# A change to a kernel

A Trainium2 kernel in raw Bass. Each change is traced through the code before it is run; then its result is given, and at the end why.

## The inputs

The reference program's inputs, by name, type and shape:

~~~text
x: float32 [1, 128, 256]
ctx_1024: float32 [1, 12544, 256]
mask_SxS2_ik0: int32 [128, 12544]
mask_BxSxS2_ff0: float32 [1, 128, 12544]
L0_xattn_W: float32 [256, 512]
L0_xattn_b: float32 [256]
L0_attn_ln_g: float32 [256]
L0_attn_ln_b: float32 [256]
L0_attn_W_qkv: float32 [256, 768]
L0_attn_b_qkv: float32 [768]
L0_attn_W_gate: float32 [256, 256]
L0_attn_b_gate: float32 [256]
L0_attn_W_proj: float32 [256, 256]
L0_attn_b_proj: float32 [256]
L0_ffn_Wg: float32 [8, 256]
L0_ffn_W1: float32 [8, 704, 256]
L0_ffn_W2: float32 [8, 704, 256]
L0_ffn_W3: float32 [8, 256, 704]
L1_xattn_w_sim: float32 [768]
L1_xattn_b_sim: float32 [1]
L1_xattn_W_qv: float32 [1024, 256]
L1_xattn_b_qv: float32 [256]
L1_attn_Wk: float32 [256, 256]
L1_attn_Wq: float32 [256, 256]
L1_attn_Wv: float32 [256, 256]
L1_attn_Wu: float32 [256, 256]
L1_attn_kln_w: float32 [16]
L1_attn_kln_b: float32 [16]
L1_attn_qln_w: float32 [16]
L1_attn_qln_b: float32 [16]
L1_ffn_ln_gamma: float32 [256]
L1_ffn_ln_beta: float32 [256]
L1_ffn_fc1_q: int32 [256, 1024]
L1_ffn_fc1_scales: float32 [2, 1024]
L1_ffn_fc1_bias: float32 [1024]
L1_ffn_fc2_q: int32 [1024, 256]
L1_ffn_fc2_scales: float32 [8, 256]
L1_ffn_fc2_bias: float32 [256]
L2_xattn_Wq: float32 [256, 256]
L2_xattn_bq: float32 [256]
L2_xattn_Wk: float32 [256, 256]
L2_xattn_bk: float32 [256]
L2_xattn_Wv: float32 [256, 256]
L2_xattn_bv: float32 [256]
L2_xattn_Wo: float32 [256, 256]
L2_xattn_bo: float32 [256]
L2_attn_Wq: float32 [256, 256]
L2_attn_Wk: float32 [256, 256]
L2_attn_Wv: float32 [256, 256]
L2_attn_Wo: float32 [256, 256]
L2_ffn_gate_w: float32 [8, 256]
L2_ffn_expert_bias: float32 [8]
L2_ffn_w_up: float32 [8, 1024, 256]
L2_ffn_w_down: float32 [8, 256, 1024]
L3_xattn_Wq: float32 [256, 256]
L3_xattn_Wk: float32 [256, 256]
L3_xattn_Wv: float32 [256, 256]
L3_xattn_Wo: float32 [256, 256]
L3_attn_q: float32 [256]
L3_attn_k: float32 [256]
L3_attn_log_decay: float32 [16]
L3_attn_norm_weight: float32 [256]
L3_attn_o_w: float32 [256, 256]
L3_ffn_gate_w: float32 [8, 256]
L3_ffn_wi_gate: float32 [8, 1024, 256]
L3_ffn_wi_up: float32 [8, 1024, 256]
L3_ffn_wo: float32 [8, 256, 1024]
~~~

## The kernel

This version passes the check below. Parts that the changes do not touch are left out, as marked.

~~~python
from contextlib import ExitStack
import numpy as np
import concourse.bass as bass
import concourse.mybir as mybir
F32 = mybir.dt.float32
F32R = mybir.dt.float32r
I32 = mybir.dt.int32
ALU = mybir.AluOpType
ACT = mybir.ActivationFunctionType
X = mybir.AxisListType.X
P = 128
D = 256
# ... lines 13 to 61 left out
    for layer in layers:
        add(layer, **(NORM if layer != "L3a" else {"dve": ["var", "xn"], "pool": ["rstd"]}))
        if layer == "L0x":
            add(layer, dve=["mean"], pe=["out"])
        elif layer == "L0a":
            add(layer, **NORM2)
            add(layer, pe=["gate_ps", "qkv_ps", "qkT_ps", "A", "num_ps", "out"],
                dve=["g", "qk", "qpar", *[f"AT{b}" for b in range(4)], "oT"], act=["sig"])
        elif layer == "L2a":
            add(layer, pe=["qkv_ps", "qkT_ps", "A", "num_ps", "out"],
                dve=["neg", "qk", "qpar", *[f"AT{b}" for b in range(4)], "oT"], act=["elu"])
        elif layer == "L1a":
            add(layer, pe=["qkv_ps", "qkT_ps", "S", *[f"turned{b}" for b in range(4)], "num_ps", "out"],
                dve=["var2", "qk", "qpar", *[f"sm{b}" for b in range(4)], "oT", "w"],
                act=["std2", "p0", "p1", "pT0", "p2", "pT1", "p3", "pT2", "pT3"])
        elif layer == "L3a":
            add(layer, pe=["oT_ps", "sum_ps", "out"], dve=["oT", "sq", "var2"], pool=["rstd2"])
        elif layer == "L1x":
            add(layer, dve=["A", "AT", "fold", "m", "max", "gmax", "bat", "f2", "total", "f0", "f1", "f1T"],
                pe=["AT_ps", "fold_ps", "m_ps", "hc_ps", "f2T_ps", "total_ps", "f0T_ps", "f1T_ps", "out"],
                pool=["gmax"], act=["bat", "f2T", "f0T"])
        elif layer == "L1f":
            add(layer, **NORM2)
            add(layer, pe=["z_ps0", "z_ps1", "yT_ps0", "yT_ps1", "out"], dve=["z0", "z1", "yT0"],
                act=["y0", "y1", "yT1"])
        elif layer in ("L2x", "L3x"):
            add(layer, pe=["q_ps", "qT_ps"], dve=["q", "q4"])
            if layer == "L3x":
                add(layer, dve=["ln", "decays"], act=[f"decay{n}" for n in range(NP)])
            add(layer, **TAIL)
        elif layer == "L0f":
            add(layer, pe=["logit"], dve=["weights"])
        elif layer == "L2f":
            add(layer, pe=["logit"], dve=["abs", "logit", "weights", "onep", "var3"], act=["prob", "e", "ln1p"],
                pool=["rstd3"])
        elif layer == "L3f":
            add(layer, pe=["logit", "pos", "tokens", "back"], dve=["logit", "onehot", "slots", "tokens", "weighted"],
                act=["prob", "tokens", "back"])
        add(layer, dve=["end"])
    return lists
TB = CH // P
PAIRS = NC * NP
KEY_UNITS = CH // (HC // 2)
VALUE_UNITS = TB // 2
TURNS = 2 * TB // 4
HR = P // 2
KEY_COPIES = 4
EARLY = 1
DECAYS_AT = 3 * NP
KEPT = {"L2x": [4, 0, 2, 2, 7, 2, 7], "L3x": [0] * 7}
DIRECT = {"L2x": 1, "L3x": 3}
LATE = [(0, 2), (0, 3), (6, 5), (6, 6)]
KEY_STEPS = [(hf, nb) for hf in range(KD) for nb in range(KEY_UNITS)]
VALUE_STEPS = {"L2x": {0: 2, 2: 3, 3: 4, 4: 5, 6: 6}, "L3x": {j: j for j in range(VALUE_UNITS)}}
RING = 3
# ... lines 117 to 124 stand in the diff
        self.kept = KEPT[layer]
        self.values = range(self.kept[0] + DIRECT[layer], VALUE_UNITS)
        units = [("K", 0, 0, nb) for nb in range(KEY_UNITS)] + [("V", 0, b) for b in self.values]
        units += [("K", 0, 1, nb) for nb in range(KEY_UNITS)]
        for m in range(PAIRS):
            at = 2 if self.values_of(m) else 3
            units += [("T", m, g) for g in range(at)] + [self.values_of(m)] + [("T", m, g) for g in range(at, TURNS)]
            if quad_turned(m) is not None:
                units.append(("O", quad_turned(m)))
            units.append(self.keys_of(m))
        units.append(("O", PAIRS // QUAD - 1))
        self.units = [u for u in units if u]
        self.at = {u: i for i, u in enumerate(self.units)}
# ... lines 138 to 144 stand in the diff
            return None
        return ("V", c + 1, self.steps[j])
    def keys_of(self, m):
# ... lines 148 to 154 stand in the diff
SPOTS = [u for u in HELD if u not in LATE]
FIRST_OUT = PASSING + AFTER[0:5]
HELD_AT = 4480
IN_ARENA = (NK - HELD_AT) // (2 * D)
IN_MASK = (CH - KD * D) // (2 * D)
IN_WIDE = 2
WIDE_AT = 3 * 4352
assert len(SPOTS) <= IN_ARENA + IN_MASK + IN_WIDE + 1
PLANS = {layer: Plan(layer) for layer in VALUE_STEPS}
def build(nc, a, layers=LAYERS):
    ctx = ExitStack()
    with ctx:
        def sb(name, shape, dt=F32):
            return ctx.enter_context(nc.sbuf_tensor(name, shape, dt))
        def sem(name):
            return ctx.enter_context(nc.semaphore(name))
        S4 = ctx.enter_context(nc.psum_tensor("S4", [P, 4, BANK], F32))
        T2 = ctx.enter_context(nc.psum_tensor("T2", [P, 2, BANK], F32))
        O2 = ctx.enter_context(nc.psum_tensor("O2", [P, 2, BANK], F32))
        S4f = S4[:, :, :].rearrange("p b n -> p (b n)")
        x = sb("x", [P, D])
        xn = sb("xn", [P, D])
        x2 = sb("x2", [P, D])
        xT = sb("xT", [P, KD, P])
        x2T = sb("x2T", [P, KD, P])
        consts = sb("consts", [P, sum(CONSTS.values())])
        slots = [max(sum(PACKS[n].values()) for n in LAYERS[i::2]) for i in range(2)]
        decays_at = sum(PACKS["L3a"][n] for n in ("proj", "log_decay", "norm"))
        assert decays_at + H * P <= slots[0]
        packs = [sb(f"packs{i}", [P, slots[i]]) for i in range(2)]
        packs1_used = max(sum(PACKS[n].values()) for n in ("L2a", "L3x", "L3f"))
        assert packs1_used + CH <= slots[1]
        arena_at = nc.sbuf_base
        arena = sb("arena", [P, NK])
        ctx_in = sb("ctx_in", [P, 2, KD, HC])
        sc = sb("sc", [P, 3, CH])
        pT_at = nc.sbuf_base
        pT2 = sb("pT", [P, 2 * CH])
        pT = pT2[:, 0:4 * BANK].rearrange("p (b n) -> p b n", b=4)
        o_sb = sb("o_sb", [P, BANK])
        mask_bias = sb("mask_bias", [P, CH])
        wide_at = nc.sbuf_base
        wide = sb("wide", [P, NP * CH])
        fb = wide[:, 0:2 * 3 * KD * 1024].rearrange("p (b n) -> p b n", b=2)
        work_at = nc.sbuf_base
        work = sb("work", [P, 1536])
        small = sb("small", [P, 512])
        q_par = [pT2[:, i * D:(i + 1) * D].rearrange("p (k n) -> p k n", k=KD) for i in range(2)]
        early_wv = mask_bias[:, 0:KD * D].rearrange("p (k n) -> p k n", k=KD)
        vv = arena[:, KD * CH:KD * CH + 2 * TB * D].rearrange("p (b t d) -> p b t d", b=2, t=TB)
        at = KD * CH + 2 * TB * D
        mask_in = arena[:, at:at + CH]
        assert at + CH <= NK
        keys_hl = nc.alloc_sbuf_tensor_at("keys_hl", [P, 2, CH], F32R, offset=arena_at)
        keys4 = nc.alloc_sbuf_tensor_at("keys4", [P, NP, CH], F32R, offset=wide_at)
# ... lines 210 to 257 left out
        at = 0
# ... lines 259 to 314 left out
        for layer in layers:
# ... lines 316 to 319 left out
            elif layer == "L1x":
                sems(layer, "ctx_in0", "ctx_in1", "ctx_in2", "ctx_in3", "s_ready", "s_taken", "p_ready", "nat_in0", "nat_in1", "nat_in2", "nat_in3", "moved", "lowered", "t_ready", "t_dve", "t_act",
                     "pv_ready")
            elif layer in ("L2x", "L3x"):
                sems(layer, "ctx_in0", "ctx_in1", "mask_in", "mask_taken", "up_taken", "keys_in00", "keys_in01",
                     "keys_in10", "keys_in11", "s_ready", "s_taken", "p_ready", "t_ready", "t_dve", "t_act", "pv_done", "o_taken",
# ... lines 326 to 329 left out
            elif layer == "L3f":
                sems(layer, *[f"{n}_in{b}" for n in ("up", "down") for b in range(4)], "g_ready", "act_done", "h_ready",
                     "t_ready", "t_dve", "t_act", "y_ready", "y_taken")
            elif layer in FF:
                sems(layer, *[f"{n}_in{b}" for n in ("up", "down") for b in range(HELD_BUFFERS[layer])], "g_ready",
                     "act_done", "h_ready", "t_act", "y_ready", "y_taken")
# ... lines 336 to 353 left out
        def _(sp):
# ... lines 355 to 402 left out
            for i, layer in enumerate(layers):
# ... lines 404 to 456 left out
                elif layer in ("L2x", "L3x"):
# ... lines 458 to 481 left out
                    def load_keys(c, hf, half):
                        sp.wait_ge(s["t_dve"], plan.emptied(("K", c, hf, 2 * half + 1)))
# ... lines 484 to 595 left out
        def _(pe):
# ... lines 597 to 697 left out
                done("pe", transposes(T2[:, 1], x2, KD), f"{layer}.x2T_ps")
            def tail(layer, wait):
                if layer == "L2x":
                    early("L3x", 0, S4[:, 0])
                else:
                    warm(S4[:, 0], wait)
                need(pe, "dve", f"{layer}.o")
                done("pe", transposes(T2[:, 1], x2, KD), f"{layer}.oT_ps")
                need(pe, "dve", f"{layer}.oT")
                done("pe", product(O2[:, 0, 0:D], oT, pk(layer, "proj", KD)), f"{layer}.out")
            def qkv(layer, src, wait):
                w = pk(layer, "qkv", KD)
                if layer == "L2a":
                    pe.wait_ge(L["L3x"]["early_taken"], 1)
                elif layer == "L0a":
                    pe.wait_ge(L["L0x"]["after_taken"], 3)
                product(S4[:, 0], src, w[:, :, 0:2 * D])
                done("pe", product(S4[:, 1, 0:D], src, w[:, :, 2 * D:3 * D]), f"{layer}.qkv_ps")
                if layer == "L0a":
                    after(3, T2[:, 1])
                    after(4, O2[:, 1])
                    after(5, S4[:, 3], 2)
                if layer == "L1a":
                    for b, bank in enumerate((T2[:, 1], O2[:, 0], O2[:, 1], T2[:, 1])):
                        early("L2x", b, bank, max(b - 2, 0))
                elif layer == "L2a":
                    early("L3x", 2, T2[:, 1])
                warm(S4[:, 2], wait)
                need(pe, "dve", f"{layer}.qk")
                done("pe", transposes(T2[:, 0], work, 2 * KD), f"{layer}.qkT_ps")
            def heads_products(layer, stage):
                for k in range(KD):
                    for odd in range(2):
                        for g in range(4):
                            own, s = slice(32 * g, 32 * g + 32), 2 * k + odd
                            kT, qT = halfT[own, k, :], q_par[odd][own, k, :]
                            last = mm(by_slot[:, s, g, :], *((qT, kT) if stage == "S" else (kT, qT)), start=True, stop=True)
                done("pe", last, f"{layer}.{stage}")
            def outputs(k, weights):
                for rows, of in ((0, v_par), (D, [ones16[:, 0:2 * DH], ones16[:, DH:3 * DH]])):
                    for odd in range(2):
                        for g in range(4):
                            at = k * P + 32 * g if rows == 0 else 0
                            last = mm(O2[32 * g:32 * g + 32, 1, rows + k * P:rows + (k + 1) * P],
                                      of[odd][:, at:at + 32], weights[:, 2 * k + odd, g, :],
                                      start=(odd == 0), stop=(odd == 1))
                return last
            def project(layer):
                need(pe, "dve", f"{layer}.oT")
                done("pe", product(O2[:, 0, 0:D], oT, pk(layer, "proj", KD)), f"{layer}.out")
            def cross(layer):
                s = L[layer]
                plan = PLANS[layer]
                wq, wk, wv = (pk(layer, n, KD) for n in ("wq", "wk", "wv"))
# ... lines 752 to 758 stand in the diff
                    bank_free(u)
                    for k in range(KD):
                        last = mm(ring(plan, u)[:, 0:HC // 2], wk[:, k, hf * P:(hf + 1) * P],
                                  ctx_in[:, nb // 2, k, (nb % 2) * (HC // 2):(nb % 2 + 1) * (HC // 2)],
                                  start=(k == 0), stop=(k == KD - 1))
                    last.then_inc(s["t_ready"], 1)
                def value_unit(c, b):
                    u = ("V", c, b)
                    pe.wait_ge(s[f"ctx_in{(2 * b + 1) // (TB // 2)}"], 16 * (c + 1))
                    bank_free(u)
                    for t in (2 * b, 2 * b + 1):
                        half, at = divmod(t, TB // 2)
                        for k in range(KD):
                            last = mm(ring(plan, u)[:, (t % 2) * D:(t % 2 + 1) * D], ctx_in[:, half, k, at * P:(at + 1) * P],
                                      wv[:, k, :], start=(k == 0), stop=(k == KD - 1))
                    last.then_inc(s["t_ready"], 1)
                def scores(m, half):
                    c, j = divmod(m, NP)
                    if j % (NP // 2) == 0:
                        pe.wait_ge(s[f"keys_in{j // (NP // 2)}{half}"], KEY_COPIES * 16 * (c + 1))
                    if m or half:
                        pe.wait_ge(s["s_taken"], 4 * m + 2 * half)
                    for n0, n1 in ((0, BANK), (BANK, HC)):
                        for i in range(2):
                            own = slice(HR * i, HR * (i + 1))
                            last = mm(S4f[:, i * 2 * BANK + n0:i * 2 * BANK + n1], q4[own, j, :],
                                      keys4[own, j, half * HC + n0:half * HC + n1], start=True, stop=True)
                    last.then_inc(s["s_ready"], 1)
                def turn(m, g):
                    u = ("T", m, g)
                    if g == 0:
                        pe.wait_ge(s["p_ready"], 2 * m + 1)
                    if 4 * g < TB <= 4 * g + 3:
                        pe.wait_ge(s["p_ready"], 2 * m + 2)
                    bank_free(u)
                    for t in range(4):
                        i, b = divmod(4 * g + t, TB)
                        last = nc.tensor.transpose(ring(plan, u)[:, t * P:(t + 1) * P],
                                                   weights_of(2 * m + i)[:, b * P:(b + 1) * P], ident)
                    last.then_inc(s["t_ready"], 1)
                def multiply(m):
                    c, j = divmod(m, NP)
                    if j == 0:
                        if c == EARLY:
                            pe.wait_ge(s["early_taken"], VALUE_UNITS)
                        else:
                            if plan.kept[c]:
                                pe.wait_ge(s["held_in"], 16 * sum(1 for k in plan.kept[0:c + 1] if k))
                            if plan.kept[c] < VALUE_UNITS:
                                pe.wait_ge(s["t_act"], plan.emptied(("V", c, VALUE_UNITS - 1)))
                    if m % QUAD == 0 and m:
# ... lines 810 to 819 stand in the diff
                            last = mm(O2[32 * g:32 * g + 32, 1, at:at + P], vv[:, c % 2, b, j * 32:(j + 1) * 32],
                                      pT2[:, t * P:(t + 1) * P], start=(n == 0), stop=(n == TB // 2 - 1))
                    last.then_inc(s["pv_done"], 1)
                def turn_quad(quad):
                    u = ("O", quad)
                    pe.wait_ge(s["o_taken"], quad + 1)
                    bank_free(u)
                    transposes(ring(plan, u), o_sb, 4).then_inc(s["t_ready"], 1)
                need(pe, "dve", f"{layer}.xT")
                for nb in range(KEY_UNITS):
                    key_unit(0, 0, nb)
                done("pe", product(O2[:, 1, 0:D], xT, wq), f"{layer}.q_ps")
                need(pe, "dve", f"{layer}.q")
                for half in range(2):
                    last = transposes(S4[:, half], work[:, BANK * (half + 1):BANK * (half + 2)], 4)
                done("pe", last, f"{layer}.qT_ps")
                for b in plan.values:
                    value_unit(0, b)
                need(pe, "dve", f"{layer}.q4")
                for half in range(2):
                    scores(0, half)
# ... lines 841 to 851 stand in the diff
                            scores(m + 1, 0)
                        turn(m, 1)
                    for g in range(2, 6):
                        turn(m, g)
                    if m + 1 < PAIRS:
                        scores(m + 1, 1)
                    turn(m, TURNS - 1)
                    if quad_turned(m) is not None:
                        turn_quad(quad_turned(m))
                    if plan.keys_of(m):
                        key_unit(*plan.keys_of(m)[1:])
                    multiply(m)
                turn_quad(PAIRS // QUAD - 1)
                tail(layer, 11)
            def dispatched(layer):
                s = L[layer]
                F = FF[layer]
                warm(S4[:, 0], 14)
                need(pe, "dve", f"{layer}.onehot")
                mm(O2[:, 1, 0:E], C["causal"], one0, start=True, stop=True)
                done("pe", mm(O2[:, 1, E:2 * E], C["causal"], one1, start=True, stop=True), f"{layer}.pos")
                warm(S4[:, 0], 10)
                need(pe, "dve", f"{layer}.slots")
                for k in range(KD):
                    last = mm(T2[:, k], xn[:, k * P:(k + 1) * P], place, start=True, stop=True)
                done("pe", last, f"{layer}.tokens")
                def up(p):
                    for j in range(2):
                        for i in range(2):
                            pe.wait_ge(s[f"up_in{(2 * p + i) % 4}"], 16 * (p // 2 + 1))
                        for n in range(2):
                            for k in range(KD):
                                for i in range(2):
                                    w = expert_up((2 * p + i) % 4).rearrange("p (j k n) -> p j k n", j=2, k=KD)
                                    at = (2 * p + i) * SLOTS
                                    last = mm(S4[i * SLOTS:(i + 1) * SLOTS, 2 * j + n], tokensT[:, k, at:at + SLOTS],
                                              w[:, j, k, n * BANK:(n + 1) * BANK], start=(k == 0), stop=(k == KD - 1))
                        last.then_inc(s["g_ready"], 1)
                def turn(p):
                    pe.wait_ge(s["h_ready"], p + 1)
                    for j in range(2):
                        transposes(T2[:, j], hid[:, j * BANK:(j + 1) * BANK], 4).then_inc(s["t_ready"], 1)
                def down(p):
                    for i in range(2):
                        pe.wait_ge(s[f"down_in{(2 * p + i) % 4}"], 16 * (p // 2 + 1))
                    pe.wait_ge(s["t_dve"], p + 1)
                    pe.wait_ge(s["t_act"], p + 1)
                    for t in range(E):
                        for i in range(2):
                            w = expert_down((2 * p + i) % 4).rearrange("p (t n) -> p t n", t=E)
                            last = mm(O2[i * SLOTS:(i + 1) * SLOTS, 0, 0:D], hidT[:, t, i * SLOTS:(i + 1) * SLOTS],
                                      w[:, t, :], start=(t == 0), stop=(t == E - 1))
                    last.then_inc(s["y_ready"], 1)
                def scatter(p):
                    pe.wait_ge(s["y_taken"], p + 1)
# ... lines 907 to 954 left out
            def dense(layer):
# ... lines 956 to 965 left out
                def down(e):
# ... lines 967 to 969 left out
                    pe.wait_ge(s["t_act"], e + 1)
# ... lines 971 to 1170 left out
        def _(act):
            def cross(layer):
                s = L[layer]
                plan = PLANS[layer]
                bias = pk(layer, "bk") if layer == "L2x" else None
                def key_unit(c, hf, nb):
                    u = ("K", c, hf, nb)
                    act.wait_ge(s["t_ready"], plan.at[u] + 1)
                    if nb % 2 == 0 and hf:
                        act.wait_ge(s[f"keys_in0{nb // 2}"], KEY_COPIES * 16 * (c + 1))
                    elif nb % 2 == 0 and c:
                        act.wait_ge(s[f"keys_in1{nb // 2}"], KEY_COPIES * 16 * c)
                    dst = keys_hl[:, 0, nb * (HC // 2):(nb + 1) * (HC // 2)]
                    src = ring(plan, u)[:, 0:HC // 2]
                    if bias is None:
                        ins = nc.scalar.activation(dst, src, ACT.Copy)
                    else:
                        ins = nc.scalar.activation(dst, src, ACT.Identity, bias=bias[:, hf:hf + 1])
                    ins.then_inc(s["up_taken"], 1)
                def value_unit(c, b):
                    u = ("V", c, b)
                    act.wait_ge(s["t_ready"], plan.at[u] + 1)
                    if c >= 2:
                        act.wait_ge(s["pv_done"], NP * (c - 1))
                    nc.scalar.activation(vv[:, c % 2, 2 * b:2 * b + 2, :].rearrange("p t n -> p (t n)"), ring(plan, u),
                                         ACT.Copy).then_inc(s["t_act"], 1)
                def take_turned(m, g):
                    u = ("T", m, g)
                    act.wait_ge(s["t_ready"], plan.at[u] + 1)
                    if m:
                        act.wait_ge(s["pv_done"], m)
                    nc.scalar.activation(pT2[:, g * BANK:(g + 1) * BANK], ring(plan, u), ACT.Copy).then_inc(s["t_act"], 1)
                def take_quad(quad):
                    act.wait_ge(s["pv_done"], QUAD * (quad + 1))
                    if quad:
                        act.wait_ge(s["t_ready"], plan.at["O", quad - 1] + 1)
                    nc.scalar.activation(o_sb[:, :], O2[:, 1, :], ACT.Copy).then_inc(s["o_taken"], 1)
                def soften(n):
                    c, h = divmod(n, H)
                    act.wait_ge(s["s_taken"], 4 * (n // 2) + 3 + n % 2)
                    nc.scalar.activation(weights_of(n), weights_of(n), ACT.Exp, bias=n_best[c % 2][:, h:h + 1],
                                         scale=-1.0, accum_out=l_new[c % 2][:, h:h + 1]).then_inc(s["p_ready"], 1)
                def decay(n):
                    if 1 <= n <= NP:
                        need(act, "dve", f"{layer}.ln")
                        for h in range(2 * n - 2, 2 * n):
                            last = nc.scalar.activation(decays[:, h, :], C["steps"], ACT.Exp, scale=lam[:, h:h + 1])
                        done("act", last, f"{layer}.decay{n - 1}")
                if bias is not None:
                    packed(act, layer)
                for nb in range(KEY_UNITS):
                    key_unit(0, 0, nb)
                for b in plan.values:
                    value_unit(0, b)
                for n in range(2):
                    for nb in (2 * n, 2 * n + 1):
# ... lines 1227 to 1232 stand in the diff
                    if quad_turned(m) is not None:
                        take_quad(quad_turned(m))
                    if plan.values_of(m):
# ... lines 1236 to 1242 stand in the diff
                        key_unit(*plan.keys_of(m)[1:])
                    if m + 1 < PAIRS:
                        soften(2 * m + 3)
                    if m % NP == NP - 2:
                        act.wait_ge(s["delta"], m // NP + 1)
                        nc.scalar.activation(alpha, alpha, ACT.Exp).then_inc(s["alpha"], 1)
                    if layer == "L3x" and m >= DECAYS_AT:
                        decay(m - DECAYS_AT)
                take_quad(PAIRS // QUAD - 1)
            def dispatched(layer):
                s = L[layer]
                need(act, "pe", f"{layer}.tokens")
                done("act", nc.scalar.activation(tokensT[:, 1], T2[:, 1], ACT.Copy), f"{layer}.tokens")
                for p in range(E // 2):
                    act.wait_ge(s["g_ready"], 2 * p + 1)
                    nc.scalar.activation(gated.rearrange("p (i n) -> p i n", i=2), S4[:, 0:2], ACT.Silu) \
                        .then_inc(s["act_done"], 1)
                    if p == 0:
                        need(act, "pe", f"{layer}.back")
                        done("act", nc.scalar.activation(backT, T2[:, 0], ACT.Copy), f"{layer}.back")
                    act.wait_ge(s["t_ready"], 2 * p + 2)
                    nc.scalar.activation(hidT[:, 4:8, :].rearrange("p t n -> p (t n)"), T2[:, 1], ACT.Copy) \
                        .then_inc(s["t_act"], 1)
            def gated_dense(layer):
                s = L[layer]
                for e in range(E):
                    act.wait_ge(s["g_ready"], 2 * e + 1)
                    if e:
                        act.wait_ge(s["h_ready"], e)
                    nc.scalar.activation(gated[:, 0:5 * P], S4f[:, 0:5 * P], ACT.Silu)
                    nc.scalar.activation(gated[0:HR, 5 * P:6 * P], S4f[0:HR, 5 * P:6 * P], ACT.Silu)
                    nc.scalar.activation(gated[0:HR, 6 * P:7 * P], S4f[HR:P, 5 * P:6 * P], ACT.Copy) \
                        .then_inc(s["act_done"], 1)
            def dense(layer):
                s = L[layer]
                for e in range(E):
                    b = e % 2
                    act.wait_ge(s["g_ready"], e + 1)
                    if e >= 2:
                        act.wait_ge(s["y_ready"], e - 1)
                    nc.scalar.activation(arena[:, b * 1024:(b + 1) * 1024].rearrange("p (i n) -> p i n", i=2),
                                         S4[:, 2 * b:2 * b + 2], ACT.Gelu).then_inc(s["t_act"], 1)
                need(act, "dve", f"{layer}.onep")
                done("act", nc.scalar.activation(head_b[:, 0:H], head_a[:, 0:H], ACT.Ln), f"{layer}.ln1p")
            def take_early(of, b, bank):
                s = L[of]
                act.wait_ge(s["early_ready"], b + 1)
                nc.scalar.activation(vv[:, EARLY % 2, 2 * b:2 * b + 2, :].rearrange("p t n -> p (t n)"), bank,
                                     ACT.Copy).then_inc(s["early_taken"], 1)
            def take_after(n, bank):
                act.wait_ge(L["L0x"]["after_ready"], n + 1)
                nc.scalar.activation(held(AFTER[n]), bank, ACT.Copy).then_inc(L["L0x"]["after_taken"], 1)
            for layer in layers:
                if layer == "L0x":
                    s = L[layer]
# ... lines 1298 to 1324 left out
                elif layer == "L1a":
# ... lines 1326 to 1335 left out
                    def take_turned(b):
                        need(act, "pe", f"{layer}.turned{b}")
                        done("act", nc.scalar.activation(matsT[:, b * BANK:(b + 1) * BANK], turned_in(b), ACT.Copy),
                             f"{layer}.pT{b}")
                    soft(0)
                    for b in range(1, 4):
                        soft(b)
                        take_turned(b - 1)
                    take_turned(3)
# ... lines 1345 to 1410 left out
        def _(dve):
# ... lines 1412 to 1476 left out
            def divide(layer, least):
                need(dve, "pe", f"{layer}.num_ps")
                denT_ps = O2[:, 1, D:2 * D].rearrange("p (k n) -> p k n", k=KD)
                if least is None:
# ... lines 1481 to 1498 left out
                link(V.tensor_tensor(eye_a, eye_a, C["before"], ALU.mult))
# ... lines 1500 to 1502 left out
            def softmax_gate(layer, bias):
                need(dve, "pe", f"{layer}.logit")
                if bias is None:
# ... lines 1506 to 1572 left out
            def cross(layer):
# ... lines 1574 to 1587 left out
                def take_turned(m, g):
                    u = ("T", m, g)
                    dve.wait_ge(s["t_ready"], plan.at[u] + 1)
                    if m:
                        dve.wait_ge(s["pv_done"], m)
                    V.tensor_copy(pT2[:, g * BANK:(g + 1) * BANK], ring(plan, u)).then_inc(s["t_dve"], 1)
# ... lines 1594 to 1602 left out
                def take_scores(n, i):
                    c, h = divmod(n, H)
                    m = n // 2
                    dve.wait_ge(s["s_ready"], 2 * m + i + 1)
                    if h == 0 and i == 0:
                        dve.wait_ge(s["mask_taken"], c + 1)
                    if i:
                        dve.wait_ge(s["s_taken"], 4 * m + n % 2 + 1)
                    elif m >= 2:
                        dve.wait_ge(s["t_ready"], plan.at["T", m - 2, TURNS - 1] + 1)
                    before, after = (n_half, n_best[c % 2]) if i else (n_best[1 - c % 2], n_half)
                    V.tensor_tensor_reduce(
                        weights_of(n)[:, i * HC:(i + 1) * HC], S4f[:, n % 2 * 2 * BANK:n % 2 * 2 * BANK + HC],
                        mask_of(c)[:, i * HC:(i + 1) * HC], 1.0, before[:, h:h + 1],
                        ALU.add, ALU.min, after[:, h:h + 1]).then_inc(s["s_taken"], 1)
# ... lines 1618 to 1623 left out
                def add_up(c):
                    acc3 = acc.rearrange("p (h d) -> p h d", h=H)
                    V.tensor_tensor(acc3, acc3, bcast(alpha, DH), ALU.mult).then_inc(s["acc_taken"], 1)
                    dve.wait_ge(s["acc_taken"], c + 1)
                    dve.wait_ge(s["t_dve"], plan.emptied(("O", 2 * c + 1)))
                    V.tensor_tensor(acc, acc, oc, ALU.add).then_inc(s["finished"], 1)
                    dve.wait_ge(s["finished"], 3 * c + 3)
                def decay(n):
                    if n == 0:
                        packed(dve, "L3a")
                        need(dve, "act", "L2f.ln1p")
                        done("dve", V.tensor_tensor(lam, lam, head_b[:, 0:H], ALU.subtract), f"{layer}.ln")
                        link(V.tensor_tensor(x2[:, :], pk("L3a", "q"), pk("L3a", "k"), ALU.mult))
                        link(V.tensor_reduce(vsum[:, 0:H], x2[:, :].rearrange("p (h d) -> p h d", h=H), X, ALU.add))
                    elif n == 1:
                        V.memset(evens, 0.0)
                        V.memset(odds, 0.0)
                        for k in range(KD):
                            w = pk("L3a", "proj", KD)[:, k, :]
                            V.tensor_scalar(w, w, pk("L3a", "norm")[:, k:k + 1], None, ALU.mult)
                    elif n < NP + 2:
                        need(dve, "act", f"{layer}.decay{n - 2}")
                        for h in range(2 * n - 4, 2 * n - 2):
                            last = V.scalar_tensor_tensor(decays[:, h, :], decays[:, h, :], vsum[:, h:h + 1], C["causal"],
                                                          ALU.mult, ALU.mult)
                        if n == NP + 1:
                            done("dve", last, f"{layer}.decays")
                for nb in range(KEY_UNITS):
                    key_unit(0, 0, nb)
                need(dve, "pe", f"{layer}.q_ps")
                rep4 = work[:, BANK:3 * BANK].rearrange("p (h d r) -> p h d r", r=4, d=DH)
                q_ps = O2[:, 1, 0:D]
                if layer == "L2x":
                    link(V.tensor_tensor(x2[:, :], q_ps, pk(layer, "bq"), ALU.add))
                    q_ps = x2[:, :]
                done("dve", V.tensor_scalar(rep4, q_ps.rearrange("p (h d) -> p h d", d=DH).unsqueeze(3)
                                            .to_broadcast([P, H, DH, 4]), -DH ** -0.5, None, ALU.mult), f"{layer}.q")
                V.memset(n_best[1], BIG)
                V.memset(acc, 0.0)
                link(V.memset(l_sum, 0.0))
                need(dve, "pe", f"{layer}.qT_ps")
                qT = S4f[:, 0:NP * P]
                q_up = pT2[:, 0:NP * P]
                q4f = q4[:, :, :].rearrange("p j n -> p (j n)")
                link(V.tensor_copy(q4f, qT))
                link(V.tensor_scalar(q_up, q4f.bitcast(F32), C["part"][:, 0:1], None, ALU.mult))
                done("dve", V.scalar_tensor_tensor(q4f, qT, C["part"][:, 1:2], q_up, ALU.mult, ALU.add), f"{layer}.q4")
                for i in range(2):
                    for n in range(2):
                        take_scores(n, i)
                    for nb in (2 * i, 2 * i + 1):
                        key_unit(0, 1, nb)
                for m in range(PAIRS):
                    c, j = divmod(m, NP)
                    if plan.values_of(m):
# ... lines 1679 to 1684 stand in the diff
                            for n in range(2):
                                take_scores(2 * m + 2 + n, 0)
                    take_turned(m, 4)
                    if m + 1 < PAIRS:
# ... lines 1689 to 1694 stand in the diff
                        key_unit(*plan.keys_of(m)[1:])
                    if j == NP - 2:
                        dve.wait_ge(s["s_taken"], 4 * (m + 2))
                        V.tensor_tensor(alpha, n_best[c % 2], n_best[1 - c % 2], ALU.subtract).then_inc(s["delta"], 1)
                    if c and j == 0:
                        sum_up(c - 1)
                        add_up(c - 1)
                    if layer == "L3x" and m >= DECAYS_AT:
                        decay(m - DECAYS_AT)
                take_quad(PAIRS // QUAD - 1)
                sum_up(NC - 1)
                add_up(NC - 1)
                link(V.reciprocal(l_sum, l_sum))
                ins = V.tensor_tensor(x2[:, :].rearrange("p (h d) -> p h d", h=H),
                                      acc.rearrange("p (h d) -> p h d", h=H), bcast(l_sum, DH), ALU.mult)
                if layer == "L2x":
                    link(ins)
                    ins = V.tensor_tensor(x2[:, :], x2[:, :], pk(layer, "bv"), ALU.add)
                done("dve", ins, f"{layer}.o")
                tail(layer)
            dve.wait_ge(x_in, 16)
            dve.wait_ge(consts_in, 16)
            for layer in layers:
                norm(layer)
                packed(dve, layer)
                if layer == "L0x":
                    s = L[layer]
                    bufs = [ctx_in[:, :, :, :].rearrange("p h k n -> p (h k n)"),
                            sc[:, 0:2, :].rearrange("p a n -> p (a n)"), arena[:, 0:KD * CH]]
                    def take_held(c):
                        for u, of in enumerate(PASSING):
                            if of[0] == c:
                                dve.wait_ge(s["held_ready"], u + 1)
                                V.tensor_copy(held(of), S4[:, u % 4]).then_inc(s["held_taken"], 1)
                    for c in range(NC):
                        dve.wait_ge(s[f"first_in{c % 3}"], 16 * (c // 3 + 1))
                        V.tensor_reduce(parts4[:, c, 0], bufs[c % 3].rearrange("p (h k n) -> p h k n", h=2, k=KD)[:, 0],
                                        X, ALU.add).then_inc(s["first_summed"], 1)
                        if c:
                            take_held(c - 1)
                    dve.wait_ge(s["first_summed"], NC)
                    dve.wait_ge(s["second_summed"], KD * NC)
                    link(V.tensor_reduce(mean, parts4.rearrange("p c h k -> p k (c h)"), X, ALU.add))
                    link(V.tensor_scalar(mean, mean, 1.0 / NK, None, ALU.mult))
                    done("dve", V.tensor_copy(x2T[:, :, :], bcast(mean, P)), f"{layer}.mean")
                    take_held(NC - 1)
                    packed(dve, layer)
                    residual(layer, "out", O2[:, 0, 0:D])
                elif layer == "L0a":
                    norm2(layer)
                    need(dve, "pe", f"{layer}.gate_ps")
                    done("dve", V.tensor_tensor(x2[:, :], O2[:, 0, 0:D], pk(layer, "b_gate"), ALU.add), f"{layer}.g")
                    prepare()
                    need(dve, "pe", f"{layer}.qkv_ps")
                    qk = work[:, 0:2 * D]
# ... lines 1750 to 1986 left out
def layout(i):
# ... lines 1988 to 1990 left out
    out = {
# ... lines 1992 to 2001 left out
        "pack_L0x": pack(blocks(L0W[:, :D].T), blocks(L0W[:, D:].T), *rows(i["L0_xattn_b"])),
# ... lines 2003 to 2005 left out
        "pack_L0f": pack(blocks(i["L0_ffn_Wg"].T)),
        "pack_L1x": pack(blocks(i["L1_xattn_W_qv"]),
                         *rows(i["L1_xattn_w_sim"], i["L1_xattn_b_sim"], i["L1_xattn_b_qv"])),
        "pack_L1a": pack(blocks(np.concatenate([i["L1_attn_Wq"].T, i["L1_attn_Wk"].T, i["L1_attn_Wv"].T], axis=1)),
                         blocks(i["L1_attn_Wu"].T),
# ... lines 2011 to 2013 left out
        "pack_L2x": pack(blocks(i["L2_xattn_Wq"].T), blocks(i["L2_xattn_Wk"].T[:, turned]),
                         *[blocks(i[f"L2_xattn_W{n}"].T) for n in "vo"], *rows(i["L2_xattn_bq"]),
                         i["L2_xattn_bk"][turned].reshape(KD, P).T, *rows(i["L2_xattn_bv"], i["L2_xattn_bo"])),
        "pack_L2a": pack(blocks(np.concatenate([i[f"L2_attn_W{n}"].T for n in "qkv"], axis=1)),
                         blocks(i["L2_attn_Wo"].T)),
        "pack_L2f": pack(blocks(i["L2_ffn_gate_w"].T), *rows(i["L2_ffn_expert_bias"])),
        "pack_L3x": pack(blocks(i["L3_xattn_Wq"]), blocks(i["L3_xattn_Wk"][:, turned]),
                         *[blocks(i[f"L3_xattn_W{n}"]) for n in "vo"]),
        "pack_L3a": pack(blocks(i["L3_attn_o_w"].T), *rows(i["L3_attn_log_decay"]),
                         i["L3_attn_norm_weight"].reshape(KD, P).T, *rows(i["L3_attn_q"], i["L3_attn_k"])),
        "pack_L3f": pack(blocks(i["L3_ffn_gate_w"].T)),
# ... lines 2025 to 2050 left out
~~~

## The check

Each version is built for the chip and then run in the instruction-level simulator with its race detector on. The run must end, and the outputs must be finite and agree with the reference within bounds. A version can fail by a data race, a semaphore race, a deadlock, NaN or inf, wrong values, a read of memory that it has not written, or a refusal by the build. The simulator fills memory that was never written with NaN and refuses most reads of bytes that still belong to an earlier tile.

## Change 1, to the kernel above

~~~diff
--- before.py
+++ after.py
@@ -117,8 +117,6 @@
 QUAD = 4
 def quad_turned(m):
     return m // QUAD - 1 if m >= QUAD and m % QUAD == 0 else None
-def emptied_by(u):
-    return "act" if u[0] == "V" or u[0] == "T" and u[2] not in (0, 4) else "dve"
 class Plan:
     def __init__(self, layer):
         self.steps = VALUE_STEPS[layer]
@@ -138,7 +136,15 @@
         self.counts = {e: [0] for e in ("act", "dve")}
         for u in self.units:
             for e in self.counts:
-                self.counts[e].append(self.counts[e][-1] + (emptied_by(u) == e))
+                self.counts[e].append(self.counts[e][-1] + (self.emptied_by(u) == e))
+    def scores_first(self, m):
+        return bool(self.keys_of(m)) or self.values_of(m) is not None
+    def dve_banks(self, m):
+        return (4, 6) if self.scores_first(m) and not self.values_of(m) else (0, 4)
+    def emptied_by(self, u):
+        if u[0] == "T":
+            return "dve" if u[2] in self.dve_banks(u[1]) else "act"
+        return "act" if u[0] == "V" else "dve"
     def values_of(self, m):
         c, j = divmod(m, NP)
         if c + 1 in (EARLY, NC) or j not in self.steps or self.steps[j] < self.kept[c + 1]:
@@ -148,7 +154,7 @@
         c, j = divmod(m, NP)
         return ("K", c + 1, *KEY_STEPS[j]) if c + 1 < NC else None
     def emptied(self, u):
-        return self.counts[emptied_by(u)][self.at[u] + 1]
+        return self.counts[self.emptied_by(u)][self.at[u] + 1]
 HELD = [(c, b) for c in range(NC) for b in range(KEPT["L2x"][c])]
 PASSING = [(c, b) for c, b in HELD if b < 2]
 AFTER = [(c, b) for c, b in HELD if b >= 2 and (c, b) not in LATE]
@@ -752,7 +758,7 @@
                 def bank_free(u):
                     if plan.at[u] >= RING:
                         v = plan.units[plan.at[u] - RING]
-                        pe.wait_ge(s[f"t_{emptied_by(v)}"], plan.emptied(v))
+                        pe.wait_ge(s[f"t_{plan.emptied_by(v)}"], plan.emptied(v))
                 def key_unit(c, hf, nb):
                     u = ("K", c, hf, nb)
                     pe.wait_ge(s[f"ctx_in{nb // 2}"], 16 * (c + 1))
@@ -810,10 +816,11 @@
                         pe.wait_ge(s["o_taken"], m // QUAD)
                     pe.wait_ge(s["t_dve"], plan.emptied(("T", m, 4)))
                     pe.wait_ge(s["t_act"], plan.emptied(("T", m, TURNS - 2)))
+                    last_bank = s[f"t_{plan.emptied_by(('T', m, TURNS - 1))}"]
                     at = m % QUAD * P
                     for n in range(TB // 2):
                         if TB + 2 * n + 1 >= 4 * (TURNS - 1) and TB + 2 * n - 1 < 4 * (TURNS - 1):
-                            pe.wait_ge(s["t_act"], plan.emptied(("T", m, TURNS - 1)))
+                            pe.wait_ge(last_bank, plan.emptied(("T", m, TURNS - 1)))
                         for g in range(4):
                             i, b = g // 2, 2 * n + g % 2
                             t = i * TB + b
@@ -841,11 +848,12 @@
                     for nb in (2 * half, 2 * half + 1):
                         key_unit(0, 1, nb)
                 for m in range(PAIRS):
-                    if plan.values_of(m):
+                    if plan.scores_first(m):
                         scores(m + 1, 0)
                         turn(m, 0)
                         turn(m, 1)
-                        value_unit(*plan.values_of(m)[1:])
+                        if plan.values_of(m):
+                            value_unit(*plan.values_of(m)[1:])
                     else:
                         turn(m, 0)
                         if m + 1 < PAIRS:
@@ -1227,6 +1235,8 @@
                         key_unit(0, 1, nb)
                     soften(n)
                 for m in range(PAIRS):
+                    if 0 not in plan.dve_banks(m):
+                        take_turned(m, 0)
                     take_turned(m, 1)
                     if not plan.values_of(m):
                         take_turned(m, 2)
@@ -1236,7 +1246,8 @@
                         value_unit(*plan.values_of(m)[1:])
                         take_turned(m, 2)
                     for g in (3, 5, 6):
-                        take_turned(m, g)
+                        if g not in plan.dve_banks(m):
+                            take_turned(m, g)
                     if m + 1 < PAIRS:
                         soften(2 * m + 2)
                     if plan.keys_of(m):
@@ -1679,6 +1690,9 @@
                         take_scores(2 * m + 2, 0)
                         take_turned(m, 0)
                         take_scores(2 * m + 3, 0)
+                    elif plan.scores_first(m):
+                        for n in range(2):
+                            take_scores(2 * m + 2 + n, 0)
                     else:
                         take_turned(m, 0)
                         if m + 1 < PAIRS:
@@ -1689,6 +1703,8 @@
                         take_scores(2 * m + 2, 1)
                     if quad_turned(m) is not None:
                         take_quad(quad_turned(m))
+                    if 6 in plan.dve_banks(m):
+                        take_turned(m, 6)
                     if m + 1 < PAIRS:
                         take_scores(2 * m + 3, 1)
                     if plan.keys_of(m):
~~~

### Trace

1. The diff, in order.
   - Hunks 1 and 2: global `emptied_by` becomes a `Plan` method. New `scores_first` and `dve_banks` give DVE the turned banks (4, 6) when a pair has keys and no value unit, else (0, 4).
   - Hunk 3: `emptied` uses the method.
   - Hunk 4: PE `bank_free` takes the semaphore name from the method.
   - Hunk 5: `multiply` waits for bank 6 on `t_dve` or `t_act`.
   - Hunk 6: PE issues `scores(m + 1, 0)` before `turn(m, 0)` for more pairs.
   - Hunks 7 and 8: ACT takes T0 when DVE does not, and skips T6 when DVE has it.
   - Hunk 9: DVE takes both first-half scores and skips T0 in the new case.
   - Hunk 10: DVE takes T6 after its `take_quad`.
   - Touched: `pT2`, the three ring banks, S4, `t_act`, `t_dve`, `s_taken`.

2. Sizes. `KEPT` has 7 entries, so NC = 7. `VALUE_STEPS["L3x"]` runs over VALUE_UNITS = 7, so TB = 14, CH = 1792, HC = 896 and TURNS = 7. `j * 32` over D = 256 gives NP = 8, so PAIRS = 56. KEY_UNITS = 4, which fits eight KEY_STEPS. `keys_of(m)` is set for m < 48. `values_of(m)` is None for c = 0 (c + 1 = EARLY) and for c = 6. So m = 0..7 all use (4, 6), and m = 48..55 use (0, 4).

3. Can the plan be constructed? The counts loop calls `self.emptied_by`, which reaches `keys_of` and `values_of`. These read `self.steps` and `self.kept`, both set before the unit loop. `KEY_STEPS` is a module constant defined above. Nothing is missing.

4. Does PE order still match `units`? For m = 0 units has T0 T1 T2 T3 T4 T5 T6 K. PE issues scores(1,0), T0, T1, T2..T5, scores(1,1), T6, K, multiply. With a value unit, units has T0 T1 V T2.. and PE does T0, T1, `value_unit`, T2. Both agree. At m = 48 the old branch runs with no keys.

5. Does moving scores first block PE? `scores(m+1, 0)` waits `s_taken >= 4(m+1)`. DVE made those four takes for pair m by the end of its iteration m - 1 (the prologue for m = 0: 4 takes against a wait of 4). At m = 7, scores(8,0) waits `keys_in00 >= KEY_COPIES*32`; its units K(1,0,0) and K(1,0,1) are issued at m = 0 and 1, so a wait on them looks back. The rest of `load_keys` is left out. No cycle shows in the printed lines.

6. ACT order against the plan. In the (4, 6) case ACT takes T0, T1, T2, T3, T5; the plan's act units in that pair are the same five in that order. In the value case ACT takes T1, V, T2, T3, T5, T6, again equal. In the tail it takes T1, T2, T3, T5, T6. The `t_act` counts are sound.

7. New ACT writer of `pT2[:, 0:512]` at m = 0. DVE used that range as `q_up` before. ACT waits for T0 in `t_ready`; PE's T0 follows `need(pe, "dve", "L2x.q4")`, which is signalled by the instruction reading `q_up`. That line orders the two. For m > 0 ACT waits `pv_done >= m`, which covers the readers of the previous pair.

8. DVE order against the plan, first trips. The prologue has 4 K units and 4 more K units, all emptied by DVE; V units belong to ACT. `t_dve` = 8. Pairs 0..3 each have T4, T6, K in the plan, and DVE does T4, T6, K. Counts reach 8 + 12 = 20. At m = 0, T4 = 9, T6 = 10, K = 11, and `multiply(0)` waits 10 for T6. Correct.

9. Is the order still the same where a quad is turned? At m = 4, `quad_turned(4)` = 0. The plan builds T0..T6, then `("O", 0)`, then K. Planned `t_dve` values: T4 = 21, T6 = 22, O = 23, K = 24. The DVE code does `take_turned(m, 4)`, `take_scores(2 * m + 2, 1)`, then `take_quad(quad_turned(m))`, and only then `take_turned(m, 6)`. The body of DVE's `take_quad` is left out, but `add_up` waits `s["t_dve"]` for `emptied(("O", 2 * c + 1))`, and `bank_free` waits `t_dve` for an O unit, so it increments `t_dve`. Real values: T4 = 21, O = 22, T6 = 23.

10. Does that stop PE instead? PE's `turn(4, 6)` frees on T3 (ACT). `turn_quad(0)` waits `o_taken >= 1` and frees on T4 (21, given). So O is produced while T6 is still unread, DVE's `take_quad` goes through, and no deadlock arises here.

11. Who trusts the value 22? `multiply(4)` sets `last_bank` to `t_dve` and waits `plan.emptied(("T", 4, 6))` = 22. For n = 5, TB + 2n + 1 = 25 >= 24 and 23 < 24, so the wait sits there. Matmuls with b = 10 then read t = 24, that is `pT2[:, 24*P:25*P]`, the start of bank 6. The 22nd increment is O's, and DVE issues the T6 copy into `pT2[:, 6*BANK:7*BANK]` after it.

12. Could another wait cover it? Between O and that matmul PE has K(1,1,0), which waits `ctx_in0` >= 32 and frees on T5 (`t_act`); `pe.wait_ge(s["t_dve"], emptied T4)` = 21; `t_act` for T5; and `o_taken >= 1`. None follows the T6 copy. ACT does not wait on it either: its key unit needs `t_ready`, and the softens need `s_taken`, at most 4*4 + 7 = 23 in soften(10), which take_scores(10,1) gives before the quad copy. Engines have independent streams synchronised only by semaphores, as the Trainium skill's architecture page states, so the PE read and the DVE write are unordered.

13. Second victim: sequence T6, O, K, T0(5). `bank_free` for T0 of pair 5 waits 22 for T6, so PE may overwrite T6's ring bank before DVE's copy has read it. K (24th) realigns the counts, and the slip recurs at m = 8 and 12 wherever (4, 6) is in force. In a value pair T6 is ACT's, so there the order holds.

14. Is this a semaphore race? All `t_dve` increments come from DVE in one queue, and the count is merely met by the wrong copy. What conflicts is memory: `pT2` bank 6 and a PSUM ring bank. Wrong or stale values could follow, but the unordered access is met first. No earlier fault was found in pairs 0..3. The forecast is a data race in L2x at m = 4, between DVE's T6 copy and PE's multiply.

Verdict before the run: it fails with a data race (chance of passing: 4 in 100).

### Result

The version failed with a data race.

~~~text
RaceCondition: Single-core race (core 0)
READ(pT) without proper synchronization with prior op WRITE(pT) which is DVE instruction #329, but this READ is only synchronized with DVE instructions through #328.
Prior Instruction I-15996 : DVE TensorCopy wait:S[L2x_pv_done]>=4 out=[dt.float32@pT_set+3072:[[3584, 128], [1, 512]]] in=[dt.float32@T2_set:[[1024, 128], [1, 512]]]  update:S[L2x_t_dve]++1
Current Instruction I-2384 :  PE Matmult out=[dt.float32@O2_set+66048:[[1024, 32], [1, 128]]] in=[dt.float32@pT_set+3072:[[3584, 128], [1, 128]], dt.float32@arena_set+6272:[[12544, 128], [1, 32]]] start_tensor_calc=False stop_tensor_calc=False tile_size=(128, 32) tile_position=(0, 64) 
~~~

## Trying a fix

Steps 9 to 11 found this fault. `pv_done>=4` and pT_set+3072 are DVE's T6 copy for m = 4; arena_set+6272 is b = 10, j = 4. Taking T6 before `take_quad` restores plan order, closing step 13's ring slip too, at every turned quad.

~~~diff
--- before.py
+++ after.py
@@ -1702,8 +1702,8 @@
                     if m + 1 < PAIRS:
                         take_scores(2 * m + 2, 1)
+                    if 6 in plan.dve_banks(m):
+                        take_turned(m, 6)
                     if quad_turned(m) is not None:
                         take_quad(quad_turned(m))
-                    if 6 in plan.dve_banks(m):
-                        take_turned(m, 6)
                     if m + 1 < PAIRS:
                         take_scores(2 * m + 3, 1)
~~~

DVE's order becomes T4, T6, O, K, as in `units`, so 22 at m = 4 means the T6 copy and 23 the quad. PE turns T6 before O, needing only ACT's T3 and the first-half scores already taken, so no cycle appears. Totals do not change. The remaining risk is a second fault in left-out lines, such as key copies gated on the old order; it looks small. Chance of passing: 88 in 100.

The patched version passed the check.

The run confirms that restoring the order cures the race; the patched version was not run on a chip. It gives up only `take_quad` running before DVE's T6 copy. "closing step 13's ring slip too" is false: `s_taken` >= 24 already ordered that bank. "at every turned quad" holds only where (4, 6) is in force. "needing only" omits `p_ready` >= 2m + 2, waited for in `turn(m, 3)`. DVE's increment in `take_quad` is unprinted.

## Why change 1 failed

The rule comes from the code: a wait on `t_dve` for a unit's planned count covers that unit only if the unit comes no later among DVE's real increments than in the plan. In the original kernel bank 6 was ACT's and the wait was on `t_act`.

A chip is exposed too: the engines synchronise only through semaphores, so PE may read stale weights, though the 20 matmuls that precede the wait may hide it (not run).

The trace in hindsight. The forecast of the trace was right, and steps 9 to 11 decided it.

Step 13 is false: "PE may overwrite T6's ring bank". Before T0 of pair 5, PE issues `scores(6, 0)`, which waits `s_taken` >= 24; that is `take_scores(11, 1)`, queued on DVE after the T6 copy. Step 14 repeats the error where it names "a PSUM ring bank" as a conflict; only `pT2` bank 6 is exposed. Step 13's "recurs at m = 8 and 12" also names the wrong pairs, since (4, 6) is in force at neither: both are value pairs in L2x and L3x; in L2x it recurs at 24, 28, 40 and 44.

Step 12 is false in "at most 4*4 + 7 = 23": `soften(11)` waits 24, but `multiply(4)` does not depend on it.

Step 9 inferred the increment in the unprinted `take_quad`; the results support it.

To carry over. When a unit moves to another engine and waits use counts computed from a planned order, list that engine's real order in every optional branch, such as the turned quad, and compare each count with the plan; then check whether some other wait already covers each victim.
